# A change to a kernel

A Trainium2 kernel in raw Bass. Each change is traced through the code before it is run; then its result is given, and at the end why.

## The inputs

From the reference program:

~~~python
kernel_name = 'mk_gnn_preln_d4_gnn_r16_9cd523'
~~~

The reference program's inputs, by name, type and shape:

~~~text
x: float32 [625, 512]
src: int32 [20000]
dst: int32 [20000]
edge_weight: float32 [20000]
node_vec1: float32 [625, 1]
L0_gnn_W_conv: float32 [512, 128]
L0_gnn_b_conv: float32 [128]
L0_gnn_W_lin: float32 [128, 512]
L0_gnn_b_lin: float32 [512]
L1_gnn_W_l: float32 [512, 512]
L1_gnn_W_r: float32 [512, 512]
L1_gnn_b: float32 [512]
L2_gnn_f_w1: float32 [64, 16]
L2_gnn_f_b1: float32 [16]
L2_gnn_f_w2: float32 [16, 16]
L2_gnn_f_b2: float32 [16]
L2_gnn_s1_w: float32 [4, 16, 512]
L2_gnn_s1_b: float32 [4, 512]
L2_gnn_b1_w: float32 [4, 16, 512]
L2_gnn_b1_b: float32 [4, 512]
L2_gnn_wq: float32 [4, 512, 512]
L2_gnn_bq: float32 [4, 512]
L2_gnn_wk: float32 [4, 512, 512]
L2_gnn_bk: float32 [4, 512]
L2_gnn_wv: float32 [4, 512, 512]
L2_gnn_bv: float32 [4, 512]
L2_gnn_wo: float32 [4, 512, 512]
L2_gnn_bo: float32 [4, 512]
L2_gnn_s2_w: float32 [4, 16, 512]
L2_gnn_s2_b: float32 [4, 512]
L2_gnn_b2_w: float32 [4, 16, 512]
L2_gnn_b2_b: float32 [4, 512]
L2_gnn_m_w1: float32 [4, 512, 512]
L2_gnn_m_b1: float32 [4, 512]
L2_gnn_m_w2: float32 [4, 512, 512]
L2_gnn_m_b2: float32 [4, 512]
L3_gnn_W_f: float32 [512, 4, 64]
L3_gnn_att_src_f: float32 [4, 64]
L3_gnn_att_dst_f: float32 [4, 64]
L3_gnn_bias_f: float32 [256]
L3_gnn_W_b: float32 [512, 4, 64]
L3_gnn_att_src_b: float32 [4, 64]
L3_gnn_att_dst_b: float32 [4, 64]
L3_gnn_bias_b: float32 [256]
L3_gnn_W_fuse: float32 [512, 512]
L3_gnn_b_fuse: float32 [512]
L3_gnn_bn_gamma: float32 [512]
L3_gnn_bn_beta: float32 [512]
~~~

## The kernel

This version passes the check below. Parts that the changes do not touch are left out, as marked.

~~~python
from contextlib import ExitStack
import numpy as np
import concourse.bass as bass
from concourse import mybir
F32 = mybir.dt.float32
F32R = mybir.dt.float32r
BF16 = mybir.dt.bfloat16
F16 = mybir.dt.float16
I32 = mybir.dt.int32
ALU = mybir.AluOpType
ACT = mybir.ActivationFunctionType
AX = mybir.AxisListType
P = 128
N = 625
NT = (N + P - 1) // P
NP = NT * P
TAIL = N - (NT - 1) * P
HALF = NP // 2
D = 512
KT = D // P
E = 20000
GROUP = 512
CH = GROUP // P
NG = (E + GROUP - 1) // GROUP
ELAST = E - (NG - 1) * GROUP
WIN = 40
PASS_MUL = 2 ** 16 // WIN + 1
assert all((i * PASS_MUL) >> 16 == i // WIN for i in range(NP + 1))
HOT = 4
assert NG % HOT == 0 and NT * 2 * WIN <= 512
ACCW = NP + WIN
BLOCKS = 4
HEADS = 4
DH = D // HEADS
L3H = 4
L3C = D // (2 * L3H)
NJ = 2 * L3H
NF = 32
C16 = 16
EPS = 1e-5
NOEDGE = -1e30
RING = 6
STAGE = 2
LAG = 3
NBIG, NROW = 3, 2
PRE_BIG = ["src", "w", "base", "dst"] + [f"l0_{t}" for t in range(NT)] + ["z1", "cond", "hall"]
MID_BIG = ["degw", "degc", "agg"] + [f"l1_{t}" for t in range(NT)]
def norm_order(ln):
    return [f"c{ln}_0", f"c{ln}_1", f"t{ln}_0", f"c{ln}_2", f"t{ln}_1", f"c{ln}_3", f"t{ln}_2",
            f"c{ln}_4", f"t{ln}_3", f"t{ln}_4"]
def values_among(norm, at):
    steps = []
    for n in norm:
        steps += [f"v{t}" for t in range(NT) if at[t] == n] + [n]
    return steps + [f"v{t}" for t in range(NT) if at[t] is None]
def attention_order(scores_first):
    steps = []
    for k in range(HEADS * NT + LAG):
        scores = [("S", k)] if k < HEADS * NT else []
        kk = k - LAG
        turned = [("PV", kk // NT - 1)] if kk >= NT and kk % NT == 0 else []
        turned += [("T", kk)] if kk >= 0 else []
        steps += scores + turned if scores_first else turned + scores
    return steps + [("PV", HEADS - 1)]
ATT = attention_order(True)
ATT_ACT = attention_order(False)
V_MADE = ("c0_3", "c0_4", "t0_4", None, None)
V_READ = ("t0_3", "t0_4", None, None, None)
BLOCK_BIG = (norm_order(0) + [f"q{h}" for h in range(HEADS)] + [f"k{h}" for h in range(HEADS)]
             + [f"{a}{b}" for a, b in ATT] + norm_order(1) + [f"m{o}" for o in range(KT)])
L3_BIG = ([f"l3_{t}" for t in range(NT)] + [f"mt{t}" for t in range(NT)] + ["as"]
          + [f"am{j}" for j in range(NJ)] + ["vt"]
          + ["vb0"] + sum([[f"vb{j + 1}", f"va{j}"] if j < NJ - 1 else [f"va{j}"] for j in range(NJ)], [])
          + ["rec"] + [f"rb{k}" for k in range(KT)] + [f"f{o}" for o in range(KT)])
PRE_ROW = ["vec", "brow"] + [f"o{t}" for t in range(NT)]
MID_ROW = [f"z{t}" for t in range(NT)] + sum([[f"r{t}", f"a{t}"] for t in range(NT)], [])
ROW_SPARE = -3 * NT % NROW
BLOCK_ROW = [f"v{t}" for t in range(NT)] + [f"spare{i}" for i in range(ROW_SPARE)] + [f"wo{t}" for t in range(NT)] + [f"m2_{t}" for t in range(NT)]
L3_ROW = [f"H{t}" for t in range(NT)] + sum([[f"P{j}a", f"P{j}b"] for j in range(NJ)], []) + [f"y{t}" for t in range(NT)]
ROW_SPLIT = (3 * P, NP - 3 * P)
NE = 4
assert PRE_BIG.index("hall") == len(PRE_BIG) - 1 and PRE_BIG.index("hall") % NBIG == 2
BIG_SPARE = -len(BLOCK_BIG) % NBIG
# ... lines 84 to 86 left out
BIGB = len(BIG0)
BIGBLK = {n: BIGB + i for i, n in enumerate(BLOCK_BIG)}
BIG3 = {n: BIGB + BLOCKS * len(BLOCK_BIG) + i for i, n in enumerate(L3_BIG)}
ROW0 = {n: i for i, n in enumerate(PRE_ROW + MID_ROW)}
ROWB = len(ROW0)
ROWBLK = {n: ROWB + i for i, n in enumerate(BLOCK_ROW)}
ROW3 = {n: ROWB + BLOCKS * len(BLOCK_ROW) + i for i, n in enumerate(L3_ROW)}
Q_CONV, Q_LIN, Q_L, Q_R = 0, 1, 2, 2 + KT
RING_BLK = 2 + 2 * KT
PERBLK = 6 * KT
F_LOADS = 3 + 2 * 4
VECS = 3 * BLOCKS * KT + 4 * KT + 1
RING_L3 = RING_BLK + BLOCKS * PERBLK
S_COND = RING_BLK
S_BLK = S_COND + 4
S_PERBLK = PERBLK + 4
S_L3 = S_BLK + BLOCKS * S_PERBLK
assert PERBLK % RING == 0 and S_PERBLK % STAGE == 0
WV, WQ, WK, WO, W1, W2 = (KT * i for i in range(6))
LN_L1, LN_IN, LN_BLK = NT, 2 * NT, 3 * NT
LN_L3 = LN_BLK + NT + BLOCKS * 2 * NT
XN_L3 = LN_BLK
def wide(ap640):
    return ap640.rearrange("p (h n) -> p h n", h=2)
def build(nc, a, out):
    ctx = ExitStack()
    with ctx:
        def sb(name, shape, dt):
            return ctx.enter_context(nc.sbuf_tensor(name, shape, dt))
        def sem(name):
            return ctx.enter_context(nc.semaphore(name))
# ... lines 118 to 206 left out
        psum = ctx.enter_context(nc.psum_tensor("psum", [P, 2 * NBIG + NROW, D], F32))
# ... lines 208 to 210 left out
        def bwide(u):
            return big[u % NBIG][:, :, 0:HALF]
        def bflat(u):
            return big[u % NBIG][:, :, :].rearrange("p h n -> p (h n)")[:, 0:NP]
        def scat(b):
            return big[b // 2][:, b % 2, 0:NT * 2 * WIN]
        def brow(u):
            return row[u % NROW][:, :]
        big_full = sem("big_full")
        big_read = sem("big_read")
        row_full = sem("row_full")
# ... lines 222 to 314 left out
        def ld_count(n):
            dmas = {S_COND + i: 6 for i in range(4)}
            for b in range(BLOCKS):
                dmas |= {S_BLK + b * S_PERBLK + PERBLK + i: 6 for i in range(4)}
            return sum(16 * dmas.get(i, 1) for i in range(n % STAGE, n + 1, STAGE))
        LD_PERBLK = ld_count(S_BLK + S_PERBLK) - ld_count(S_BLK)
        def ringpart(m):
            return ringw[:, m % RING, 0, :], ringw[:, m % RING, 1, :]
        def wait_apart(eng, semaphore, value):
            eng.wait_ge(semaphore, value)
            if not isinstance(value, int):
                eng.nop(nofuse=True)
        block = ctx.enter_context(nc.Block())
        def item_used(eng, n):
            j, st = divmod(n, NT)
            if st < NT - 1:
                eng.wait_ge(p_used, j * (NT - 1) + st + 1)
            else:
                eng.wait_ge(row_full, ROW3[f"P{j}b"] + 1)
        def pool_l3(g, rstd_of, rest):
            def item(i):
                rest(S_L3 + i, ringpart(RING_L3 + i))
            item(2)
            for t in range(NT):
                rstd_of(LN_L3 + t, t)
            item(3)
            g.wait_ge(row_full, ROWB + BLOCKS * len(BLOCK_ROW))
            for t in range(NT):
                g.tensor_scalar(mask[:, t, :], mask[:, t, :], DH ** -0.5, flag[:, 3, t:t + 1], ALU.mult, ALU.add).then_inc(m3_up, 1)
            g.memset(Hx[:, :, :, L3C:2 * L3C], 1.0).then_inc(one_up, 1)
            for i in range(KT):
                item(KT + i)
            for n in range(NJ * NT):
                j, st = divmod(n, NT)
                if st < NT - 1:
                    g.wait_ge(e_up, j * (NT - 1) + st + 1)
                else:
                    g.wait_ge(big_read, BIG3[f"va{j}"] + 1)
                m = mask[:, st, :] if j < L3H else maskT[:, st, :]
                g.tensor_tensor(ebuf[n % NE], ebuf[n % NE], m, ALU.add).then_inc(em_up, 1)
            for o in range(KT):
                g.wait_ge(bn_up, 3 * o + 3)
                g.tensor_scalar(bnc[:, 0, o:o + 1], mv3[:, o, 1:2], EPS, 1.0, ALU.add, ALU.mult).then_inc(bn_eps_up, 1)
                g.wait_ge(bn_eps_up, o + 1)
                g.tensor_tensor(bnc[:, 1, o:o + 1], bnc[:, 0, o:o + 1], half[:, 0:1], ALU.pow).then_inc(bn_rstd_up, 1)
        def act_l3(act, high, turned_relu):
            def item(i):
                high(S_L3 + i, ringpart(RING_L3 + i)[0])
            act.wait_ge(row_read, ROWB + BLOCKS * len(BLOCK_ROW))
            for i, n in enumerate(("L3_gnn_att_src_", "L3_gnn_att_dst_")):
                for d in range(2):
                    act.dma_start(bias[:, i, d * L3H * L3C:(d + 1) * L3H * L3C],
                                  a[n + "fb"[d]].rearrange("h c -> (h c)").partition_broadcast(P)).then_inc(bias_ld, 16)
            act.activation(l3pick, ident[0:2 * NJ, 0:2 * NJ], ACT.Copy).then_inc(l3hi_up, 1)
            act.activation(l3pair.rearrange("p (j c) -> p j c", j=NJ), ident[0:NJ, 0:NJ].unsqueeze(2).broadcast_to([NJ, NJ, L3C]),
                           ACT.Copy).then_inc(l3hi_up, 1)
            for t in range(NT):
                if t < 4:
                    item(2 + t)
                turned_relu(BIG3[f"l3_{t}"], 0, t)
            for t in range(NT):
                act.wait_ge(row_full, ROW3[f"H{t}"] + 1)
                act.activation(Hx[:, t, :, :].rearrange("p k (s c) -> p k s c", s=3)[:, :, 0:3:2, :],
                               brow(ROW3[f"H{t}"]).rearrange("p (k s c) -> p k s c", k=NJ // 2, s=2), ACT.Copy).then_inc(hx_up, 1)
            act.wait_ge(big_read, BIG3["mt0"])
            for t in range(NT):
                act.wait_ge(big_full, BIG3[f"mt{t}"] + 1)
                act.activation(maskT[:, t, :], bflat(BIG3[f"mt{t}"]), ACT.Copy).then_inc(big_read, 1)
            item(6)
            item(7)
            def rows_high(name, rows):
                act.wait_ge(big_full, BIG3[name] + 1)
                act.activation(l3rows[0:rows, 0, :], bflat(BIG3[name])[0:rows, :], ACT.Copy).then_inc(l3hi_up, 1)
            def sums(j):
                mine, other = (j % 2) * L3C, (1 - j % 2) * L3C
                act.wait_ge(row_full, ROW3[f"P{j}b"] + 1)
                if j >= 2:
                    act.wait_ge(den_full, j - 1)
                for h in range(2):
                    act.activation(den_row[h][other:other + 1], brow(ROW3[f"P{j}{'ab'[h]}"])[other:other + 1, 0:ROW_SPLIT[h]], ACT.Copy).then_inc(den_up, 1)
                for h in range(2):
                    act.activation(comb[mine:mine + L3C, j // 2, h * ROW_SPLIT[0]:h * ROW_SPLIT[0] + ROW_SPLIT[h]],
                                   brow(ROW3[f"P{j}{'ab'[h]}"])[mine:mine + L3C, 0:ROW_SPLIT[h]], ACT.Copy).then_inc(row_read, 1)
            rows_high("as", NJ)
            rows_high("vt", 2 * NJ)
            act.wait_ge(as_up, 2)
            def comb_high(k):
                act.wait_ge(big_read, BIG3[f"rb{k}"] + 1)
                act.activation(combT[:, 0, k, :], comb[:, k, :], ACT.Identity, bias=l3col[:, 0, k:k + 1]).then_inc(comb_hi_up, 1)
            for n in range(NJ * NT):
                j, st = divmod(n, NT)
                act.wait_ge(em_up, n + 1)
                act.activation(ebuf[n % NE], ebuf[n % NE], ACT.Exp, bias=l3s[:, 4, st, j:j + 1]).then_inc(p_up, 1)
                if st == 0 and j:
                    sums(j - 1)
            sums(NJ - 1)
            rows_high("rec", NJ)
            for k in range(KT):
                comb_high(k)
            for o in range(KT):
                act.wait_ge(sh_up, 3 * o + 3)
                act.activation(fT[:, o, :], fT[:, o, :], ACT.Relu, bias=bnc[:, 3, o:o + 1], scale=bnc[:, 2, o:o + 1]).then_inc(fn_up, 1)
        def pe_l3(pe, turn_norm):
# ... lines 418 to 420 left out
            for t in range(NT):
# ... lines 422 to 425 left out
                for d in range(2):
                    def weight(k):
                        return [r[:, (k % 2) * w:(k % 2 + 1) * w] for r in ringpart(RING_L3 + 2 * d + k // 2)]
                    ins = row_mm(pe, brow(u)[:, d * w:(d + 1) * w], sum([parts(tile_of(yT, k, t), weight(k)) for k in range(KT)], []))
                ins.then_inc(row_full, 1)
            pe.wait_ge(m3_up, NT)
            for t in range(NT):
# ... lines 433 to 444 left out
            def spread(u, i, n):
                free_big(pe, u)
                pick = l3pick[0:n, i:i + 1].broadcast_to([n, P])
                wide_mm(pe, u, [(pick, l3rows[0:n, part, :]) for part in range(2)]).then_inc(big_full, 1)
# ... lines 449 to 458 left out
            def den_turn(j):
                at = (1 - j % 2) * L3C
                pe.wait_ge(den_up, 2 * j + 2)
                pe.wait_ge(row_read, ROW3[f"P{j}b"] + 1)
                for t in range(NT):
                    h, c = (0, t * P) if t < 3 else (1, t * P - ROW_SPLIT[0])
                    ins = pe.matmul(den_col[:, t * NJ + j:t * NJ + j + 1], den_row[h][at:at + 1, c:c + P], ident[at:at + 1, at:at + 1],
                                    start=True, stop=True, skip_group_check=True)
                ins.then_inc(den_full, 1)
# ... lines 468 to 470 left out
            for n in range(NJ * NT):
# ... lines 472 to 482 left out
                for h in range(2):
                    lo = h * ROW_SPLIT[0]
                    ins = pe.matmul(brow(ROW3[f"P{j}{'ab'[h]}"])[:, 0:ROW_SPLIT[h]], lhs, ebuf[n % NE][:, lo:lo + ROW_SPLIT[h]],
                                    start=(st == 0), stop=(st == NT - 1))
                ins.then_inc(*((p_used, 1) if st < NT - 1 else (row_full, 2)))
            den_turn(NJ - 1)
            u = BIG3["rec"]
# ... lines 490 to 506 left out
            for t in range(NT):
                u = ROW3[f"y{t}"]
                free_row(pe, u)
                for o in range(KT):
                    ins = pe.transpose(brow(u)[:, o * P:(o + 1) * P], fT[:, o, t * P:(t + 1) * P], ident[:, :])
                ins.then_inc(row_full, 1)
        def dve_l3(dve, tile_stats, relu_norm, step):
            f32 = lambda ap: ap.bitcast(F32)
# ... lines 515 to 530 left out
            dve.wait_ge(att_up, 2 * NT)
            dve.tensor_scalar(l3s[:, 3, :, :], l3s[:, 0, :, :], 0.8, None, ALU.mult).then_inc(as_up, 1)
            dve.tensor_scalar(l3s[:, 4, :, :], l3s[:, 0, :, :], 0.2, None, ALU.mult).then_inc(as_up, 1)
            def rows_rest(name, rows, nth):
                u = BIG3[name]
                dve.wait_ge(big_read, u)
                dve.wait_ge(l3hi_up, nth)
                dve.tensor_tensor(l3rows[0:rows, 1, :], bflat(u)[0:rows, :], f32(l3rows[0:rows, 0, :]), ALU.subtract).then_inc(big_read, 1)
# ... lines 539 to 558 left out
            def comb_rest(k):
                dve.wait_ge(comb_hi_up, k + 1)
                dve.scalar_tensor_tensor(combT[:, 1, k, :], comb[:, k, :], l3col[:, 0, k:k + 1], f32(combT[:, 0, k, :]),
                                         ALU.add, ALU.subtract).then_inc(comb_lo_up, 1)
            def second_branch(j):
                u = BIG3[f"vb{j}"]
                dve.wait_ge(big_full, u + 1)
                if j >= 2:
                    dve.wait_ge(big_read, BIG3[f"va{j - 2}"] + 1)
                dve.tensor_copy(wide(vbrow[j % 2]), bwide(u)).then_inc(big_read, 1)
# ... lines 569 to 582 left out
            sums = l3s[:, 2, :, :].rearrange("p t j -> p (t j)")
            dve.tensor_scalar(sums, den_col, 1e-16, None, ALU.add).then_inc(rec_up, 1)
            dve.wait_ge(rec_up, 1)
            dve.reciprocal(sums, sums).then_inc(rec_up, 1)
# ... lines 587 to 595 left out
            for o in range(KT):
                u = BIG3[f"f{o}"]
                dve.wait_ge(big_full, u + 1)
                dve.tensor_scalar(wide(fT[:, o, :]), bwide(u), l3col[:, 1, o:o + 1], None, ALU.add).then_inc(big_read, 1)
                dve.wait_ge(big_read, u + 1)
                for i, (lo, hi) in enumerate(((0, HALF), (HALF, N))):
# ... lines 602 to 611 left out
            for t in range(NT):
                u = ROW3[f"y{t}"]
                dve.wait_ge(row_full, u + 1)
                dve.tensor_tensor(x[:, t, :], x[:, t, :], brow(u), ALU.add).then_inc(row_read, 1)
        def finish(sp):
            for t in range(NT):
                sp.wait_ge(row_read, ROW3[f"y{t}"] + 1)
                rows = TAIL if t == NT - 1 else P
                sp.dma_start(out[t * P:t * P + rows, :], x[0:rows, t, :]).then_inc(stored, 16)
            sp.wait_ge(stored, 16 * NT)
        @block.sync
        def _(sp):
# ... lines 624 to 635 left out
            def stage(n, src, it=0):
                if n >= STAGE:
                    sp.wait_ge(split_done, n - STAGE + 1 + it * S_PERBLK)
                to = raw[:, n % STAGE, :]
                if len(src.shape) == 3:
                    to = to.rearrange("p (k c) -> p k c", k=src.shape[1])
                sp.dma_start(to, src).then_inc(raw_ld[n % STAGE], 16)
            def stage_cond(n, w, b, extra, it=0):
                sp.wait_ge(split_done, n - STAGE + 1 + it * S_PERBLK)
                for i in range(4):
                    sp.dma_start(raw[32 * i:32 * i + C16, n % STAGE, :], w).then_inc(raw_ld[n % STAGE], 16)
                sp.dma_start(raw[C16:P:32, n % STAGE, :], b.unsqueeze(0).broadcast_to([4, D])).then_inc(raw_ld[n % STAGE], 16)
                c = extra.shape[1]
                sp.dma_start(raw[C16 + 1:P:32, n % STAGE, :].rearrange("p (k c) -> p k c", c=c),
                             extra[0:4, :].unsqueeze(1).broadcast_to([4, D // c, c])).then_inc(raw_ld[n % STAGE], 16)
            def columns(w, h):
                return w[:, h * P:(h + 1) * P].rearrange("(k p) c -> p k c", p=P)
# ... lines 653 to 683 left out
                stage_cond(S_L3 - 4 + i, w[BLOCKS - 1], b[BLOCKS - 1], extra)
            for i, w in enumerate((a["L3_gnn_W_f"], a["L3_gnn_W_b"])):
                for j in range(2):
                    stage(S_L3 + 2 * i + j, w[2 * j * P:2 * (j + 1) * P].rearrange("(k p) h c -> p k (h c)", p=P))
            for i in range(KT):
                stage(S_L3 + KT + i, columns(a["L3_gnn_W_fuse"], i))
            finish(sp)
        def pool_l2(g, rstd_of, rest, rest_cond):
            for i in range(4):
                rest_cond(S_COND + i, i, behind=LN_IN + i - 1 if i else None)
                rstd_of(LN_IN + i, i)
            rstd_of(LN_IN + NT - 1, NT - 1)
            for i in range(2):
                rest(S_BLK + i, ringpart(RING_BLK + i))
            for t in range(NT):
                rstd_of(LN_BLK + t, NT + t)
            with g.Fori(0, BLOCKS) as it:
                def rests(q, first, last):
                    for i in range(first, last):
                        rest(S_BLK + q + i, ringpart(RING_BLK + q + i), it)
                def add_bias(ln, t, b):
                    g.wait_ge(y1_up, it * 2 * NT + ln * NT + t + 1)
                    g.tensor_tensor(z[:, t, :], z[:, t, :], bias[:, b, :], ALU.add).then_inc(xb_up, 1)
                rests(WV, 2, KT)
                rests(WQ, 0, 2)
                for t in range(NT):
                    g.wait_ge(vhi_up, it * NT + t + 1)
                    g.tensor_tensor(vrow[:, 1, t, :], vbuf[:, t % 2, :], vrow[:, 0, t, :].bitcast(F32), ALU.subtract).then_inc(vlo_up, 1)
                rests(WQ, 2, KT)
                rests(WK, 0, 2)
                g.wait_ge(bias_ld, 48 * it + 48)
                for t in range(NT):
                    add_bias(0, t, 1)
                    rests(WK + 2 + t, 0, 1)
                rests(WO + NT - 2, 0, KT + 4 - NT)
                for k in range(HEADS * NT):
# ... lines 720 to 723 left out
                    rstd_of(LN_BLK + it * 2 * NT + NT + t, t)
                rests(W1, 2, KT)
                for t in range(NT):
                    add_bias(1, t, 2)
                    if t in (1, 2):
                        rests(W2, t - 1, t)
                rests(W2, 2, KT)
                for i in range(4):
                    tile = LN_BLK + (it + 1) * 2 * NT + i
                    rest_cond(S_BLK + PERBLK + i, i, it, behind=tile - 2 if i >= 2 else None)
                    if i >= 1:
                        rstd_of(tile - 1, NT + i - 1)
                for i in range(2):
                    rest(S_BLK + S_PERBLK + i, ringpart(RING_BLK + i), it)
                    rstd_of(LN_BLK + (it + 1) * 2 * NT + 3 + i, NT + 3 + i)
        @block.gpsimd
        def _(g):
            own = [0]
            def step(ins):
                own[0] += 1
                ins.then_inc(gstep, 1)
                g.wait_ge(gstep, own[0])
            step(g.memset(ident[:, :], 0.0))
            g.affine_select(out=ident[:, :], in_=ident[:, :], compare_op=ALU.not_equal, fill=1.0, base=0,
                            pattern=[[-1, P]], channel_multiplier=1).then_inc(const0, 1)
            g.memset(ones[:, :], 1.0).then_inc(const0, 1)
            step(g.memset(half[:, :], -0.5))
# ... lines 751 to 763 left out
            for i in range(8):
                if i:
                    g.wait_ge(cb_one, i)
                g.affine_select(out=fcol[:, 2:3], in_=fcol[:, 2:3], compare_op=ALU.not_equal, fill=1.0,
                                base=-(32 * (i // 2) + C16 + i % 2), pattern=[[0, 1]], channel_multiplier=1).then_inc(cb_one, 1)
            def rstd_of(i, slot):
                wait_apart(g, aggr_up, i + 1)
                g.tensor_scalar(veps[:, slot:slot + 1], mv[:, slot, 1:2], EPS, 1.0, ALU.add, ALU.mult).then_inc(eps_up, 1)
                g.wait_ge(eps_up, i + 1)
                g.tensor_tensor(rstd[:, slot:slot + 1], veps[:, slot:slot + 1], half[:, 0:1], ALU.pow).then_inc(rstd_up, 1)
            def rest(n, to, it=0):
                g.wait_ge(shi_up, n + 1 + it * S_PERBLK)
                g.tensor_tensor(to[1], raw[:, n % STAGE, :], to[0].bitcast(F32), ALU.subtract).then_inc(split_done, 1)
            def rest_cond(n, kind, it=0, behind=None):
                if behind is None:
                    g.wait_ge(split_done, n + it * S_PERBLK)
                else:
                    g.wait_ge(rstd_up, behind + 1)
                r = raw[:, n % STAGE, :]
                to = condw[:, kind, :]
                g.wait_ge(shi_up, n + 1 + it * S_PERBLK)
                lo = slice(P // 2, P)
                g.tensor_tensor(to[lo, :], r[lo, :], to[lo, :].bitcast(F32), ALU.subtract).then_inc(split_done, 1)
                g.wait_ge(split_done, n + 1 + it * S_PERBLK)
            for t in range(NT):
                rstd_of(t, t)
# ... lines 790 to 820 left out
            pool_l3(g, rstd_of, rest)
        def act_l2(act, high):
            with act.Fori(0, BLOCKS) as it:
                nb, nr = it * len(BLOCK_BIG), it * len(BLOCK_ROW)
                def highs(q, first, last):
                    for i in range(first, last):
                        high(S_BLK + q + i, ringpart(RING_BLK + q + i)[0], it)
                def turned(ln, t):
                    u = BIGBLK[f"t{ln}_{t}"]
                    act.wait_ge(big_full, u + nb + 1)
                    act.activation(yT[:, 0, :, t * P:(t + 1) * P], bflat(u)[:, 0:D].rearrange("p (k n) -> p k n", k=KT),
                                   ACT.Copy).then_inc(yhi_up, 1)
                act.wait_ge(row_read, ROWB + nr)
                for i, b in enumerate(("bv", "bo", "m_b2")):
                    act.dma_start(bias[:, i, :], a["L2_gnn_" + b][it].partition_broadcast(P)).then_inc(bias_ld, 16)
                for n in values_among([f"t0_{t}" for t in range(NT)], V_READ):
                    t = int(n[-1])
                    if n[0] == "v":
                        act.wait_ge(row_read, ROWBLK[n] + nr + 1)
                        act.activation(vrow[:, 0, t, :], vbuf[:, t % 2, :], ACT.Copy).then_inc(vhi_up, 1)
                        continue
                    if t < 4:
                        highs((WV, WQ)[t // 2], (t + 2) % KT, (t + 2) % KT + 1)
                    turned(0, t)
                highs(WQ, 2, KT)
                highs(WK, 0, 2)
                for i, to in enumerate((qT, kT)):
                    for h in range(HEADS):
                        u = BIGBLK["qk"[i] + str(h)]
                        act.wait_ge(big_full, u + nb + 1)
                        act.activation(wide(to[:, 0, h, :]), bwide(u), ACT.Identity,
                                       bias=bqk[:, i, bass.ds(it * KT + h, 1)]).then_inc(qkhi_up, 1)
                        n = i * HEADS + h + 2
                        highs((WK, WO, W1)[n // KT], n % KT, n % KT + 1)
                for what, k in ATT_ACT:
# ... lines 856 to 868 left out
                for t in range(NT):
                    turned(1, t)
                    if t == 2:
                        act.wait_ge(row_full, ROWBLK["wo4"] + nr + 1)
                    if t >= 2:
                        highs((W1, W1, W2)[t - 2], (2, 3, 0)[t - 2], (3, 4, 1)[t - 2])
                highs(W2, 1, 2)
                for o in range(KT):
                    act.wait_ge(big_read, BIGBLK[f"m{o}"] + nb + 1)
                    act.activation(kT[:, 0, o, :], rbuf[:, o % 2, :], ACT.Copy).then_inc(hhi_up, 1)
                    if o < 2:
                        highs(W2, 2 + o, 3 + o)
                    else:
                        for i in (2 * o - 4, 2 * o - 3):
                            high(S_BLK + PERBLK + i, condw[:, i, :], it)
                for i in range(2):
                    high(S_BLK + S_PERBLK + i, ringpart(RING_BLK + i)[0], it)
        @block.scalar
        def _(act):
            def high(n, to, it=0):
                act.wait_ge(raw_ld[n % STAGE], ld_count(n) + it * LD_PERBLK)
                act.activation(to, raw[:, n % STAGE, :], ACT.Copy).then_inc(shi_up, 1)
            act.wait_ge(const1, 4)
            act.dma_start(tmp64[0][:, 0:N], a["node_vec1"].rearrange("n o -> o n").broadcast_to([2 * NF, N])).then_inc(f_ld, 16)
            act.dma_start(f_w1[:, :], a["L2_gnn_f_w1"]).then_inc(f_ld, 16)
            act.dma_start(fcol[0:C16, 3:4], a["L2_gnn_f_b1"].unsqueeze(1)).then_inc(f_ld, 16)
            for i in range(4):
                act.dma_start(f_w2[:, 32 * i:32 * i + C16], a["L2_gnn_f_w2"]).then_inc(f_ld, 16)
                act.dma_start(fcol[32 * i:32 * i + C16, 2:3], a["L2_gnn_f_b2"].unsqueeze(1)).then_inc(f_ld, 16)
# ... lines 898 to 901 left out
            def turned_relu(u, i, t):
                act.wait_ge(big_full, u + 1)
                act.activation(yT[:, 0, :, t * P:(t + 1) * P], bflat(u)[:, 0:D].rearrange("p (k n) -> p k n", k=KT),
                               ACT.Relu).then_inc(yhi_up, 1)
# ... lines 906 to 932 left out
            for t in range(NT):
                act.activation(adj[:, 0, t, :], cnt_acc[:, t, :], ACT.Copy,
                               accum_out=flag[:, 0, t:t + 1]).then_inc(chi_up, 1)
            act.wait_ge(row_full, ROW0["o4"] + 1)
            high(RING + 1, ringpart(RING + 1)[0])
            for t in range(NT):
                turned_relu(BIG0[f"l1_{t}"], NT + t, t)
            for t in range(NT):
                act.wait_ge(row_full, ROW0[f"z{t}"] + 1)
                act.activation(vrow[:, 0, t, :], brow(ROW0[f"z{t}"]), ACT.Copy).then_inc(zhi_up, 1)
                if t == NT - 1:
                    for m in range(RING + 2, RING_BLK):
                        high(m, ringpart(m)[0])
                act.wait_ge(clamp_up, t + 1)
                act.activation(mask[:, t, :], mask[:, t, :], ACT.Ln).then_inc(ln_up, 1)
            for t in range(NT):
                if t:
                    high(S_COND + t - 1, condw[:, t - 1, :])
                act.wait_ge(row_read, ROW0[f"a{t}"] + 1)
                if t >= 2:
                    act.wait_ge(l1p_up, t - 1)
                act.activation(sg[:, t % 2, :], t2[:, t % 2, :], ACT.Sigmoid).then_inc(gate_up, 1)
            for i in range(2):
                high(S_BLK + i, ringpart(RING_BLK + i)[0])
            act_l2(act, high)
            act_l3(act, high, turned_relu)
        def wide_mm(pe, u, terms):
            for i, (l, r) in enumerate(terms):
                for h in range(2):
                    ins = pe.matmul(big[u % NBIG][:, h, 0:HALF], l, r[:, h * HALF:(h + 1) * HALF],
                                    start=(i == 0), stop=(i == len(terms) - 1))
            return ins
        def row_mm(pe, to, terms):
            for i, (l, r) in enumerate(terms):
                ins = pe.matmul(to, l, r, start=(i == 0), stop=(i == len(terms) - 1))
            return ins
        def parts(l, r):
            return [(l[0], r[0]), (l[0], r[1]), (l[1], r[0])]
        def free_big(pe, u, it=0):
            if u >= NBIG:
                pe.wait_ge(big_read, u - NBIG + 1 + it)
        def free_row(pe, u, it=0):
            if u >= NROW:
                pe.wait_ge(row_read, u - NROW + 1 + it)
        def turn(pe, u, src, n):
            for k in range(n):
                ins = pe.transpose(bflat(u)[:, k * P:(k + 1) * P], src[:, k * P:(k + 1) * P], ident[:, :])
            return ins
        def wcol(m, k):
            return [w[:, k * P:(k + 1) * P] for w in ringpart(m)]
        def tile_of(t2, k, t):
            return [t2[:, s, k, t * P:(t + 1) * P] for s in range(2)]
        def both(t2, k):
            return [t2[:, s, k, :] for s in range(2)]
        def pe_l2(pe):
            pe.wait_ge(condT_up, 2)
            with pe.Fori(0, BLOCKS) as it:
                nb, nr, ns = it * len(BLOCK_BIG), it * len(BLOCK_ROW), it * S_PERBLK
                def cond(ln, t):
                    u = BIGBLK[f"c{ln}_{t}"]
                    free_big(pe, u, nb)
                    if t == 0:
                        pe.wait_ge(split_done, S_COND + 2 * ln + 2 + ns)
                    for i in range(2):
                        ins = pe.matmul(big[u % NBIG][:, i, :], condT[:, t * P:(t + 1) * P], condw[:, 2 * ln + i, :], start=True, stop=True)
                    ins.then_inc(big_full, 1)
                def turn_y(ln, t):
                    u = BIGBLK[f"t{ln}_{t}"]
                    free_big(pe, u, nb)
                    pe.wait_ge(big_read, BIGBLK[f"c{ln}_{t}"] + nb + 1)
                    turn(pe, u, ybuf[:, t % 2, :], KT).then_inc(big_full, 1)
                def values(t):
                    u = ROWBLK[f"v{t}"]
                    free_row(pe, u, nr)
                    pe.wait_ge(big_read, BIGBLK[f"t0_{t}"] + nb + 1)
                    if t == 0:
                        pe.wait_ge(split_done, S_BLK + WV + KT + ns)
                    row_mm(pe, brow(u)[:, :], sum([parts(tile_of(yT, k, t), ringpart(RING_BLK + WV + k)) for k in range(KT)], [])).then_inc(
                        row_full, 1 + ROW_SPARE * (t == NT - 1))
                for n in values_among(norm_order(0), V_MADE):
# ... lines 1013 to 1016 left out
                for i in range(2):
                    for h in range(HEADS):
                        u = BIGBLK["qk"[i] + str(h)]
                        free_big(pe, u, nb)
                        q = (WQ, WK)[i] + h
                        pe.wait_ge(split_done, S_BLK + q + 1 + ns)
                        wide_mm(pe, u, sum([parts(wcol(RING_BLK + q, k), both(yT, k)) for k in range(KT)], [])).then_inc(big_full, 1)
                for what, k in ATT:
                    u = BIGBLK[f"{what}{k}"]
# ... lines 1026 to 1038 left out
                pe.wait_ge(big_read, BIGBLK["PV3"] + nb + 1)
                pe.wait_ge(split_done, S_BLK + WO + KT + ns)
                def out_row(t):
                    u = ROWBLK[f"wo{t}"]
                    free_row(pe, u, nr)
                    row_mm(pe, brow(u)[:, :], sum([parts(tile_of(qT, h, t), ringpart(RING_BLK + WO + h)) for h in range(HEADS)], [])).then_inc(row_full, 1)
                out_row(0)
                rows = 1
# ... lines 1047 to 1052 left out
                for o in range(KT):
                    u = BIGBLK[f"m{o}"]
                    free_big(pe, u, nb)
                    pe.wait_ge(split_done, S_BLK + W1 + o + 1 + ns)
                    wide_mm(pe, u, sum([parts(wcol(RING_BLK + W1 + o, k), both(yT, k)) for k in range(KT)], [])).then_inc(
                        big_full, 1 + BIG_SPARE * (o == KT - 1))
                pe.wait_ge(hlo_up, (it + 1) * KT)
                pe.wait_ge(split_done, S_BLK + W2 + KT + ns)
                for t in range(NT):
                    u = ROWBLK[f"m2_{t}"]
                    free_row(pe, u, nr)
                    row_mm(pe, brow(u)[:, :], sum([parts(tile_of(kT, k, t), ringpart(RING_BLK + W2 + k)) for k in range(KT)], [])).then_inc(row_full, 1)
        @block.tensor
        def _(pe):
# ... lines 1067 to 1081 left out
            def turn_norm(u, i, t):
                free_big(pe, u)
                pe.wait_ge(xn_up, i + 1)
                turn(pe, u, xn[:, t % 2, :], KT).then_inc(big_full, 1)
# ... lines 1086 to 1088 left out
            pe.wait_ge(vec_ld, 16 * 9)
            pe.transpose(brow(u)[:, 0:VECS], vec[:, :], ident[0:VECS, 0:VECS]).then_inc(row_full, 1)
            u = BIG0["z1"]
            free_big(pe, u)
# ... lines 1093 to 1100 left out
            pe.wait_ge(split_done, Q_LIN + 1)
            row_mm(pe, brow(u)[:, :], parts([bc_hl[:, 0, :], bc_hl[:, 1, :]], ringpart(Q_LIN))).then_inc(row_full, 1)
            u = BIG0["cond"]
            free_big(pe, u)
# ... lines 1105 to 1148 left out
            for t in range(NT):
                u = ROW0[f"o{t}"]
                free_row(pe, u)
                row_mm(pe, brow(u)[:, :], parts([aT[:, s, t * P:(t + 1) * P] for s in range(2)], ringpart(Q_LIN))).then_inc(row_full, 1)
            for t in range(NT):
                turn_norm(BIG0[f"l1_{t}"], LN_L1 + t, t)
            pe.wait_ge(split_done, Q_L + KT)
            for t in range(NT):
                u = ROW0[f"z{t}"]
                free_row(pe, u)
                pe.wait_ge(big_read, BIG0[f"l1_{t}"] + 1)
                row_mm(pe, brow(u)[:, :], sum([parts(tile_of(yT, k, t), ringpart(Q_L + k)) for k in range(KT)], [])).then_inc(row_full, 1)
            pe.wait_ge(split_done, Q_R + KT)
            pe.wait_ge(clo_up, NT)
            for t in range(NT):
                u = ROW0[f"r{t}"]
                free_row(pe, u)
                row_mm(pe, brow(u)[:, :], sum([parts(tile_of(yT, k, t), ringpart(Q_R + k)) for k in range(KT)], [])).then_inc(row_full, 1)
                u = ROW0[f"a{t}"]
                pe.wait_ge(row_read, ROW0["z4"] + 1)
                free_row(pe, u)
                row_mm(pe, brow(u)[:, :], sum([parts(tile_of(adj, st, t), both(vrow, st)) for st in range(NT)], [])).then_inc(row_full, 1)
            pe_l2(pe)
            pe_l3(pe, turn_norm)
        def dve_l2(dve, tile_stats, normalise, f32):
            dve.wait_ge(mask_up, NT)
            for t in range(NT):
# ... lines 1176 to 1178 left out
                dve.wait_ge(xn_up, LN_IN + t + 1)
                dve.tensor_scalar(z[:, t, :], xn[:, t % 2, :], 0.0, None, ALU.max).then_inc(z_up, 1)
                dve.wait_ge(z_up, t + 1)
                tile_stats(LN_BLK + t, NT + t, z[:, t, :])
            with dve.Fori(0, BLOCKS) as it:
# ... lines 1184 to 1197 left out
                def turned_rest(ln, t):
                    u = BIGBLK[f"t{ln}_{t}"]
                    dve.wait_ge(yhi_up, 2 * NT + it * 2 * NT + ln * NT + t + 1)
                    dve.tensor_tensor(yT[:, 1, :, t * P:(t + 1) * P], bflat(u)[:, 0:D].rearrange("p (k n) -> p k n", k=KT),
                                      f32(yT[:, 0, :, t * P:(t + 1) * P]), ALU.subtract).then_inc(big_read, 1)
                def residual(name, t, xb, i, slot):
                    u = ROWBLK[f"{name}{t}"]
                    dve.wait_ge(row_full, u + nr + 1)
                    dve.wait_ge(xb_up, xb)
                    dve.tensor_tensor(z[:, t, :], brow(u)[:, :], z[:, t, :], ALU.add).then_inc(row_read, 1)
                    dve.wait_ge(row_read, u + nr + 1)
                    tile_stats(i, slot, z[:, t, :])
                def values(t):
                    u = ROWBLK[f"v{t}"]
                    dve.wait_ge(bias_ld, 48 * it + 48)
                    dve.wait_ge(row_full, u + nr + 1)
                    if t >= 2:
                        dve.wait_ge(vlo_up, it * NT + t - 1)
                    dve.tensor_tensor(vbuf[:, t % 2, :], brow(u), bias[:, 0, :], ALU.add).then_inc(
                        row_read, 1 + ROW_SPARE * (t == NT - 1))
# ... lines 1218 to 1274 left out
        def _(dve):
            own = [0]
            def step(ins):
                own[0] += 1
                ins.then_inc(dstep, 1)
                dve.wait_ge(dstep, own[0])
            def f32(ap):
                return ap.bitcast(F32)
# ... lines 1283 to 1308 left out
            step(dve.tensor_copy(span_i[:, 0:1], span[:, 1:2]))
            dve.tensor_scalar(span_i[:, 1:2], span_i[:, 0:1], 16, None, ALU.arith_shift_right).then_inc(w_ready, 1)
            step(dve.tensor_copy(w_part[:, 0, :, :], w_col[:, :, :]))
            for i in (1, 2):
# ... lines 1313 to 1317 left out
            def tile_stats(i, slot, src):
                dve.bn_stats(stats[:, slot, :], src).then_inc(st_up, 1)
                wait_apart(dve, st_up, i + 1)
                dve.bn_aggr(mv[:, slot, :], stats[:, slot, :]).then_inc(aggr_up, 1)
            def normalise(i, ixn, slot, src, t):
                dve.wait_ge(rstd_up, i + 1)
                dve.tensor_scalar(xn[:, t % 2, :], src, mv[:, slot, 0:1], rstd[:, slot:slot + 1],
                                  ALU.subtract, ALU.mult).then_inc(xn_up, 1)
            def turned_rest(u, i, t):
                dve.wait_ge(yhi_up, i + 1)
                dve.scalar_tensor_tensor(yT[:, 1, :, t * P:(t + 1) * P], bflat(u)[:, 0:D].rearrange("p (k n) -> p k n", k=KT),
                                         0.0, f32(yT[:, 0, :, t * P:(t + 1) * P]), ALU.max, ALU.subtract).then_inc(big_read, 1)
            def relu_norm(first, slot0, names, yfirst):
                for t in range(NT + 1):
                    if t < NT:
                        if t >= 2:
                            dve.wait_ge(big_full, names[t - 2] + 1)
                        normalise(first + t, first + t, slot0 + t, x[:, t, :], t)
                    if t >= 1:
                        turned_rest(names[t - 1], yfirst + t - 1, t - 1)
# ... lines 1338 to 1345 left out
            MAGIC = 1.5 * 2.0 ** 23
            step(dve.tensor_scalar(kf, ph, float(1 / (2 * np.pi)), MAGIC, ALU.mult, ALU.add))
            step(dve.tensor_scalar(kf, kf, MAGIC, None, ALU.subtract))
            TURN_HI = 6.28125
# ... lines 1350 to 1356 left out
            u = ROW0["vec"]
            dve.wait_ge(row_full, u + 1)
            dve.tensor_copy(cols[:, :], brow(u)[:, 0:VECS]).then_inc(row_read, 1)
            dve.wait_ge(row_read, u + 1)
            u = BIG0["z1"]
            dve.wait_ge(big_full, u + 1)
            z1 = mask[0:C16, 1, :]
            dve.tensor_scalar(wide(z1), big[u % NBIG][0:C16, :, 0:HALF], fcol[0:C16, 3:4], None, ALU.add).then_inc(big_read, 1)
            step(dve.tensor_scalar(bc_hl[:, 0, :], ones[:, :], bconv[:, 0:1], None, ALU.mult))
            dve.scalar_tensor_tensor(bc_hl[:, 1, :], ones[:, :], bconv[:, 0:1], f32(bc_hl[:, 0, :]), ALU.mult, ALU.subtract).then_inc(bconv_up, 1)
# ... lines 1367 to 1369 left out
            dve.wait_ge(col_ld, 16 * 2)
            dve.wait_ge(row_full, u + 1)
            dve.tensor_tensor(bias[:, 0, :], brow(u)[:, :], bias[:, 0, :], ALU.add).then_inc(row_read, 1)
            u = BIG0["cond"]
            dve.wait_ge(cb_one, 8)
            dve.wait_ge(big_full, u + 1)
            ct = mask[:, 4, :]
            dve.tensor_scalar(wide(ct), bwide(u), fcol[:, 2:3], None, ALU.add).then_inc(big_read, 1)
            dve.wait_ge(big_read, u + 1)
            step(dve.tensor_copy(condT[:, :], ct))
# ... lines 1380 to 1383 left out
            with dve.Fori(0, passes + 1) as kp:
                def hot(g, b):
                    dve.wait_ge(scat_full, kp * NG + g + 1)
                    for j in range(CH - 1):
                        ins = dve.tensor_scalar(hot_src[b][:, j, :], iota16[:, :], src_col[:, j, bass.ds(g, 1)], None, ALU.is_equal)
                    ins.then_inc(hot_src_up, 1)
                    dve.tensor_tensor(hot_dst[:, b, :, 0:WIN], iota16[:, 0:WIN].unsqueeze(1).broadcast_to([P, CH, WIN]),
                                      dst_rel[:, :, bass.ds(g, 1)].broadcast_to([P, CH, WIN]), ALU.is_equal).then_inc(hot_dst_up, 1)
                def add(g, b):
                    w0 = dve.value_load(base_i[0:1, bass.ds(g, 1)], min_val=0, max_val=NP)
                    dve.wait_ge(scat_full, kp * NG + g + HOT + 1)
                    dve.wait_ge(scat_read, kp * NG + g + HOT)
                    win = adjacc[:, :, :, bass.ds(w0, WIN)]
                    dve.tensor_tensor(win, scat(b).rearrange("p (t c n) -> p t c n", t=NT, c=2), win, ALU.add).then_inc(scat_read, 1)
# ... lines 1398 to 1404 left out
                for b in range(HOT):
                    add(NG - HOT + b, b)
                dve.tensor_scalar(dst_rel[:, :, :], dst_rel[:, :, :], float(WIN), None, ALU.subtract).then_inc(pass_up, 1)
                dve.tensor_scalar(base_f[0:1, :], base_f[0:1, :], float(WIN), float(NP), ALU.add, ALU.min).then_inc(pass_up, 1)
                dve.wait_ge(pass_up, kp * 3 + 2)
# ... lines 1410 to 1415 left out
            def own_sums(name, to):
                u = BIG0[name]
                dve.wait_ge(big_full, u + 1)
                for t in range(NT):
                    ins = dve.tensor_tensor_reduce(xn[:, t // KT, (t % KT) * P:(t % KT + 1) * P], bflat(u)[:, t * P:(t + 1) * P],
                                                   ident[:, :], 1.0, 0.0, ALU.mult, ALU.add, to[:, t:t + 1])
                ins.then_inc(big_read, 1)
                dve.wait_ge(big_read, u + 1)
# ... lines 1424 to 1484 left out
NAMES = (
# ... lines 1486 to 1493 left out
def kernel(**inputs):
# ... lines 1495 to 1500 left out
    for name in NAMES:
        v = np.ascontiguousarray(inputs[name])
        arrays["in_" + name] = v
        aps[name] = nc.dram_tensor("in_" + name, v.shape, mybir.dt.from_np(v.dtype), kind="ExternalInput").ap()
    out = nc.dram_tensor("out_x", (N, D), F32, kind="ExternalOutput").ap()
# ... lines 1506 to 1509 left out
~~~

## The check

Each version is built for the chip and then run in the instruction-level simulator with its race detector on. The run must end, and the outputs must be finite and agree with the reference within bounds. A version can fail by a data race, a semaphore race, a deadlock, NaN or inf, wrong values, a read of memory that it has not written, or a refusal by the build. The simulator fills memory that was never written with NaN and refuses most reads of bytes that still belong to an earlier tile.

## Change 1, to the kernel above

~~~diff
--- before.py
+++ after.py
@@ -64,7 +64,7 @@
     return steps + [("PV", HEADS - 1)]
 ATT = attention_order(True)
 ATT_ACT = attention_order(False)
-V_MADE = ("c0_3", "c0_4", "t0_4", None, None)
+V_MADE = ("t0_3", "t0_4", None, None, None)
 V_READ = ("t0_3", "t0_4", None, None, None)
 BLOCK_BIG = (norm_order(0) + [f"q{h}" for h in range(HEADS)] + [f"k{h}" for h in range(HEADS)]
              + [f"{a}{b}" for a, b in ATT] + norm_order(1) + [f"m{o}" for o in range(KT)])
@@ -334,10 +334,12 @@
         def pool_l3(g, rstd_of, rest):
             def item(i):
                 rest(S_L3 + i, ringpart(RING_L3 + i))
-            item(2)
-            for t in range(NT):
-                rstd_of(LN_L3 + t, t)
-            item(3)
+            for i in range(3, NT):
+                rstd_of(LN_L3 - NT + i, NT + i)
+            for i in range(4):
+                item(i)
+                rstd_of(LN_L3 + i, i)
+            rstd_of(LN_L3 + NT - 1, NT - 1)
             g.wait_ge(row_full, ROWB + BLOCKS * len(BLOCK_ROW))
             for t in range(NT):
                 g.tensor_scalar(mask[:, t, :], mask[:, t, :], DH ** -0.5, flag[:, 3, t:t + 1], ALU.mult, ALU.add).then_inc(m3_up, 1)
@@ -369,8 +371,8 @@
             act.activation(l3pair.rearrange("p (j c) -> p j c", j=NJ), ident[0:NJ, 0:NJ].unsqueeze(2).broadcast_to([NJ, NJ, L3C]),
                            ACT.Copy).then_inc(l3hi_up, 1)
             for t in range(NT):
-                if t < 4:
-                    item(2 + t)
+                for i in range((0, 2, 4, 5, 6)[t], (2, 4, 5, 6, 6)[t]):
+                    item(i)
                 turned_relu(BIG3[f"l3_{t}"], 0, t)
             for t in range(NT):
                 act.wait_ge(row_full, ROW3[f"H{t}"] + 1)
@@ -693,9 +695,7 @@
                 rest_cond(S_COND + i, i, behind=LN_IN + i - 1 if i else None)
                 rstd_of(LN_IN + i, i)
             rstd_of(LN_IN + NT - 1, NT - 1)
-            for i in range(2):
-                rest(S_BLK + i, ringpart(RING_BLK + i))
-            for t in range(NT):
+            for t in range(3):
                 rstd_of(LN_BLK + t, NT + t)
             with g.Fori(0, BLOCKS) as it:
                 def rests(q, first, last):
@@ -704,6 +704,9 @@
                 def add_bias(ln, t, b):
                     g.wait_ge(y1_up, it * 2 * NT + ln * NT + t + 1)
                     g.tensor_tensor(z[:, t, :], z[:, t, :], bias[:, b, :], ALU.add).then_inc(xb_up, 1)
+                for i in range(2):
+                    rests(WV, i, i + 1)
+                    rstd_of(LN_BLK + it * 2 * NT + 3 + i, NT + 3 + i)
                 rests(WV, 2, KT)
                 rests(WQ, 0, 2)
                 for t in range(NT):
@@ -733,9 +736,6 @@
                     rest_cond(S_BLK + PERBLK + i, i, it, behind=tile - 2 if i >= 2 else None)
                     if i >= 1:
                         rstd_of(tile - 1, NT + i - 1)
-                for i in range(2):
-                    rest(S_BLK + S_PERBLK + i, ringpart(RING_BLK + i), it)
-                    rstd_of(LN_BLK + (it + 1) * 2 * NT + 3 + i, NT + 3 + i)
         @block.gpsimd
         def _(g):
             own = [0]
@@ -830,6 +830,9 @@
                     act.wait_ge(big_full, u + nb + 1)
                     act.activation(yT[:, 0, :, t * P:(t + 1) * P], bflat(u)[:, 0:D].rearrange("p (k n) -> p k n", k=KT),
                                    ACT.Copy).then_inc(yhi_up, 1)
+                highs(WV, 0, 2)
+                act.wait_ge(row_full, ROWB + nr)
+                highs(WV, 2, KT)
                 act.wait_ge(row_read, ROWB + nr)
                 for i, b in enumerate(("bv", "bo", "m_b2")):
                     act.dma_start(bias[:, i, :], a["L2_gnn_" + b][it].partition_broadcast(P)).then_inc(bias_ld, 16)
@@ -839,8 +842,8 @@
                         act.wait_ge(row_read, ROWBLK[n] + nr + 1)
                         act.activation(vrow[:, 0, t, :], vbuf[:, t % 2, :], ACT.Copy).then_inc(vhi_up, 1)
                         continue
-                    if t < 4:
-                        highs((WV, WQ)[t // 2], (t + 2) % KT, (t + 2) % KT + 1)
+                    if 1 <= t <= 2:
+                        highs(WQ, t - 1, t)
                     turned(0, t)
                 highs(WQ, 2, KT)
                 highs(WK, 0, 2)
@@ -881,8 +884,6 @@
                     else:
                         for i in (2 * o - 4, 2 * o - 3):
                             high(S_BLK + PERBLK + i, condw[:, i, :], it)
-                for i in range(2):
-                    high(S_BLK + S_PERBLK + i, ringpart(RING_BLK + i)[0], it)
         @block.scalar
         def _(act):
             def high(n, to, it=0):
@@ -952,8 +953,6 @@
                 if t >= 2:
                     act.wait_ge(l1p_up, t - 1)
                 act.activation(sg[:, t % 2, :], t2[:, t % 2, :], ACT.Sigmoid).then_inc(gate_up, 1)
-            for i in range(2):
-                high(S_BLK + i, ringpart(RING_BLK + i)[0])
             act_l2(act, high)
             act_l3(act, high, turned_relu)
         def wide_mm(pe, u, terms):
~~~

### Trace

1. The hunks in order.
 - `V_MADE`: PE makes v0 before `t0_3` and v1 before `t0_4`; v2, v3 and v4 come last. Touches row banks and `row_full`.
 - `pool_l3`: adds rstd of 58 and 59 (slots 8, 9), then items 0..3 interleaved with rstd 60..63, then 64. Touches `split_done`, `rstd_up`.
 - `act_l3`: items 0,1 / 2,3 / 4 / 5 at t = 0..3. Touches `shi_up` and ring slots.
 - `pool_l2` before the loop: the two rests are removed and rstd covers only tiles 0..2.
 - Pool loop head: WV0, rstd +3, WV1, rstd +4 are added.
 - Pool loop tail: the same work is removed.
 - `act_l2` head: WV0, WV1, a `row_full` wait, WV2, WV3.
 - `act_l2` norm loop: WQ0 at t=1, WQ1 at t=2.
 - `act_l2` tail and the Act code before it lose highs 0 and 1.

2. Constants: NT=5, KT=4, RING=6, STAGE=2, RING_BLK=10, PERBLK=24, S_BLK=14, S_PERBLK=28, S_L3=126, RING_L3=106, LN_BLK=15, LN_L3=60. ROWB is 7+15=22 and BLOCK_ROW has 16 entries with ROW_SPARE=1.

3. Is each item split exactly once and in order? Old trip it=0 ended with items 42 and 43; new trip it=1 starts with `rests(WV, i, i + 1)`, n=14+28 and 15+28, the same items. Trip 0 takes 14 and 15, formerly done before the loop. The last trip formerly ended at 42+84=126 and 127; now `item(0)` and `item(1)` take those in `pool_l3`. Act issues WV0..3, WQ0, WQ1, then `highs(WQ, 2, KT)`: increasing. In L3 the ranges give 0,1 | 2,3 | 4 | 5 | none, then 6 and 7. Both sequences are complete.

4. Are the `raw_ld` thresholds equal to the old ones? `ld_count(n) + it * LD_PERBLK` counts one parity. A block has 14 items of each parity, two of them cond items with six DMAs, so the even-parity difference also serves odd n. High(15, it=1) equals the old high(43, it=0). In L3, `ld_count(126)` counts all four blocks. The `shi_up` wait of pool item 0 is 127, the 127th high. Closed.

5. Are the rstd indices continuous? Before the loop: 15, 16, 17. Trip 0 head: 18, 19; middle: 20..24; tail with tile=25+i: 25, 26, 27. Trip 1 head: 28, 29. The last tail does 55, 56, 57. `pool_l3` then does `LN_L3 - NT + i`, 58 and 59, in slots 8 and 9, and then 60..64 in slots 0..4. Each `eps_up` wait of i+1 meets its own increment. `rest_cond` with `behind=tile - 2` still names the last rstd before it; that part of the tail is unchanged.

6. Ring overwrites at the head of the Act loop. WV0 and WV1 are parts 10 and 11, slots 4 and 5. On trip 0 these held Q_L+2 and Q_L+3, read by the z rows; Act waited for `row_full` of z4. On later trips they held W1+2 and W1+3; Act waited for `big_read` of m2 and m3 in the hhi loop. Sound.

7. WV2 and WV3 are slots 0 and 1. On trip 0 they held parts 6 and 7 (Q_R), read by the r rows; on later trips W2+0 and W2+1, read by all m2 rows. Does anything order the overwrite, now that it precedes the `row_read` wait? `act.wait_ge(row_full, ROWB + nr)` needs 22 on trip 0, reached by a4, and 38 on trip 1, reached by m2_4. The Trainium skill's TensorE page states that matmuls complete in program order, so every reader is done. Pool's low halves follow through `shi_up`. The same wait covers WQ0 and WQ1, slots 2 and 3, over parts 8, 9 or W2+2, W2+3.

8. WQ2 and WQ3 return to slots 4 and 5, over WV0 and WV1. `V_READ` puts v4 last in the Act loop, and its activation waits for `row_read` of v4, after the values matmuls. `highs(WQ, 2, KT)` comes after. Closed.

9. L3 slots: items 0,1 take 4,5 over W1; items 2..5 take 0..3 over W2. `act_l3` first waits for `row_read` of every block row. Items 6,7 overwrite 0,1, after `row_full` of H4. Closed.

10. Can the head of the loop deadlock? Act WV2 needs raw slot 0, staged after `split_done` covers WV0; Pool does that right after Act's high of WV0. Act WV3 needs WV1 split, which stands behind rstd +3, that is `aggr_up` for the previous m2_3 tile. That residual waits for `row_full` and `xb_up`; Pool gave all five `add_bias(1, ...)` earlier, and PE's m2 rows need W2 and `hlo_up`, both past. WV2's rest stands behind rstd +4, likewise from m2_4. No edge returns to Act's new highs. On trip 0, the stats of tiles 3 and 4 need rstd of LN_IN, all given before the loop.

11. PE order with the new `V_MADE`: c0 c1 t0 c2 t1 c3 t2 c4 v0 t3 v1 t4 v2 v3 v4. Act order: t0 t1 t2 v0 t3 v1 t4 v2 v3 v4. v0 is made before t3 on PE, so Act's wait for v0 before t3 is met. v0 waits for `big_read` of t0_0 and all of WV; Pool splits WV0..3 before its `vhi_up` waits. v2 needs v0 read, which precedes t3. The DVE order of these steps is left out; the printed `values` needs only `bias_ld`, the v rows and `vlo_up`, and moving v0 past c4 matches `V_READ`.

12. Act's WQ0 before turned(0,1) needs WV2 split, and WQ1 before turned(0,2) needs WV3 split: both are behind Pool's head only. Pool's rest of WQ1 needs Act at t=2, which needs t0_1 from PE, issued before v0. No cycle.

13. Deadlock in L3? Pool: 58, 59, item0, 60, item1, 61, item2, 62, item3, 63, 64. Act does items 0,1 before l3_0. Item 2 on Act follows turned_relu of l3_0, which needs xn from rstd 60, already given. Item 3's raw needs item 1 split, before rstd 61. DVE's normalise of tile 2 needs rstd 62, after item 2: reachable, since Act needs only l3_0 and item 0 split. Tile 3 needs rstd 63, after item 3, which Act does before turned_relu of l3_1. Act items 4 and 5 need 2 and 3 split. The DVE lines that make the L3 stats are left out, but the old order also required them at this point.

14. New semaphore users: `row_full` up to the blocks' end is raised only by PE, and `split_done`, `rstd_up` and `eps_up` only by Pool. The values of `row_full` match the cumulative count, the spare included. No new increment exists.

15. Forecast: no fault found. The riskiest new access is Act's write of WV2 and WV3 over W2+0 and W2+1 ahead of the `row_read` wait; `act.wait_ge(row_full, ROWB + nr)` closes it. What remains is the unseen DVE order around the values, which should follow `V_READ`. The version should pass.

Verdict before the run: it passes the check (chance of passing: 90 in 100).

### Result

The version passed the check.

## Why change 1 passed

A near version deadlocked:

~~~text
DeadlockException: Deadlock detected!
simulate(): machine quiescent with 40 timeline(s) still parked — deadlock:
  core 0 I-1021: parked on SemWait { wait: SyncWait { sync_type: semaphore, id: 144, ant_name: Some("eps_up"), wait_mode: sem_ge_imm, wait_value: Some(61), wait_reg: None }, receive_overhead_ns: 35 }
  core 0 I-1818: parked on SemWait { wait: SyncWait { sync_type: semaphore, id: 100, ant_name: Some("big_full"), wait_mode: sem_ge_imm, wait_value: Some(333), wait_reg: None }, receive_overhead_ns: 8 }
[cut]
~~~

From that version to this one:

~~~diff
--- before.py
+++ after.py
@@ -335,4 +335,6 @@
             def item(i):
                 rest(S_L3 + i, ringpart(RING_L3 + i))
+            for i in range(3, NT):
+                rstd_of(LN_L3 - NT + i, NT + i)
             for i in range(4):
                 item(i)
~~~

The easiest break lies in the moved normalisation work. The loop tail no longer calls `rstd_of` for the next block's tiles 3 and 4. The loop head does it instead with `rstd_of(LN_BLK + it * 2 * NT + 3 + i, NT + 3 + i)`, and no head follows the last trip. Tiles 58 and 59 therefore fall to `pool_l3`, where `rstd_of(LN_L3 - NT + i, NT + i)` supplies them.

The near version lacks exactly those two lines. The last tail ends at tile 57, so `eps_up` stands at 58. `rstd_of(LN_L3 + i, i)` with i = 0 raises it to 59, then waits for `i + 1` = 61. Only Pool raises it, so Pool stops. The message shows that wait: `eps_up`, `wait_value: Some(61)`. With the two lines the count is 61 at that point.

The other parked wait, `big_full` at 333, is likely that for `l3_0`: 20 early entries plus four blocks of 78 give index 332, but the padding lines are left out. That turn needs `xn_up`, which needs the missing `rstd_up`.

The rule comes from the code: `rstd_of` waits on an absolute tile index, so no index may be skipped. The ring reuse is held separately by `act.wait_ge(row_full, ROWB + nr)`. No run shows its removal.

On a chip. No chip run of this version is shown, and a pass in the simulator leaves that open.

The trace in hindsight. The forecast was right. Step 5 decided it: it lists the tiles through 55..57, then 58 and 59 in slots 8 and 9, then 60..64, and concludes that each `eps_up` wait meets its own increment. The near run confirms that this continuity is what matters.



Step 15 named the ring write of WV2 and WV3 as the riskiest access; the near run tests the tile count instead, which step 5 had already closed. Steps 11 and 13 rested partly on left-out DVE lines, and step 13 leaned on the old order for the L3 statistics. The pass settles both doubts for the simulator.

To carry over. When per-iteration work moves from a loop's tail to the next trip's head, check that the first trip's share leaves the prologue and that the last trip's share is done after the loop. Count each semaphore that is waited on by absolute index across that exit.
